# Rescheduling the per-batch software pipeline across all four compute engines, centred on the second WKV branch and the Q/K/V projections

A Trainium2 kernel in raw Bass, reviewed for correctness before it was run.

## The reference

~~~python
import numpy as np
import jax
import jax.numpy as jnp
def _softmax(x, axis=-1):
    return jax.nn.softmax(x, axis=axis)
def _gelu(x):
    return jax.nn.gelu(x, approximate=True)
def _silu(x):
    return jax.nn.silu(x)
def _sigmoid(x):
    return jax.nn.sigmoid(x)
def _layernorm(x, axis=-1, eps=1e-05):
    m = jnp.mean(x, axis=axis, keepdims=True)
    v = jnp.var(x, axis=axis, keepdims=True)
    return (x - m) / jnp.sqrt(v + eps)
def _scatter_add(tgt, idx, src, axis=0):
    return tgt.at[idx].add(src)
def _segment_sum(src, seg, n):
    return jax.ops.segment_sum(src, seg, n)
kernel_name = 'mk_adaln_attn_ffn_d1_seqx_r8_682e4a'
def setup_inputs(seed: int=0):
    np.random.seed(seed)
    _w = jnp.asarray
    def _rec_inputs():
        import jax
        import jax.numpy as jnp
        _rk = jax.random.key(seed)
        x = -0.000125 + 0.9999 * jax.random.normal(jax.random.fold_in(_rk, 1), (4, 256, 256), jnp.float32)
        _lenS = 256 - jax.random.randint(jax.random.fold_in(_rk, 7), (4,), 0, max(1, 256 // 4) + 1, jnp.int32)
        _lenS2 = 256 - jax.random.randint(jax.random.fold_in(_rk, 8), (4,), 0, max(1, 256 // 4) + 1, jnp.int32)
        fside_BxSxS_0 = -1.52775e-05 + 0.999936 * jax.random.normal(jax.random.fold_in(_rk, 11), (4, 256, 256), jnp.float32)
        cond_512 = -5.03954e-05 + 1.00559 * jax.random.normal(jax.random.fold_in(_rk, 12), (4, 64), jnp.float32)
        return (x, fside_BxSxS_0, cond_512)
    x, fside_BxSxS_0, cond_512 = _rec_inputs()
    def _L0_cond_setup():
        import jax, jax.numpy as jnp
        from jax import lax
        import numpy as np
        B, T, C, TD = (8, 256, 256, 64)
        def _bi_wkv(r, k, v, w, u, time_emb):
            tf = jax.nn.sigmoid(jnp.sum(time_emb, axis=-1))[:, None, None]
            decay = jnp.exp(-jnp.exp(w.astype(jnp.float32)))[None, :] * (0.5 + 0.5 * tf[:, :, 0])
            kf = k.astype(jnp.float32)
            vf = v.astype(jnp.float32)
            ek = jnp.exp(jnp.minimum(kf, 30.0))
            ekv = ek * vf
            def step(carry, x):
                a, b = carry
                ekv_t, ek_t = x
                a = a * decay + ekv_t
                b = b * decay + ek_t
                return ((a, b), (a, b))
            ekv_t = jnp.swapaxes(ekv, 0, 1)
            ek_t = jnp.swapaxes(ek, 0, 1)
            init = (jnp.zeros_like(decay), jnp.zeros_like(decay))
            _, (nf, df) = lax.scan(step, init, (ekv_t, ek_t))
            _, (nb, db) = lax.scan(step, init, (ekv_t, ek_t), reverse=True)
            nf = jnp.swapaxes(nf, 0, 1)
            df = jnp.swapaxes(df, 0, 1)
            nb = jnp.swapaxes(nb, 0, 1)
            db = jnp.swapaxes(db, 0, 1)
            euk = jnp.exp(jnp.minimum(u.astype(jnp.float32)[None, None, :] + kf, 30.0))
            num = nf + nb - ekv + euk * vf
            den = df + db - ek + euk
            base = jax.nn.sigmoid(r.astype(jnp.float32)) * (num / jnp.maximum(den, 1e-08))
            out = base * (0.8 + 0.2 * tf)
            return out.astype(r.dtype)
        key = jax.random.key(seed)
        ks = jax.random.split(key, 6)
        return {'r': jax.random.normal(ks[0], (B, T, C), dtype=jnp.float32), 'k': jax.random.normal(ks[1], (B, T, C), dtype=jnp.float32), 'v': jax.random.normal(ks[2], (B, T, C), dtype=jnp.float32), 'w': jax.random.normal(ks[3], (C,), dtype=jnp.float32), 'u': jax.random.normal(ks[4], (C,), dtype=jnp.float32), 'time_emb': jax.random.normal(ks[5], (B, TD), dtype=jnp.float32)}
    _L0_cond_all = _L0_cond_setup()
    _L0_cond_in = {k: v for k, v in _L0_cond_all.items() if k in ('w', 'u')}
    del _L0_cond_all
    def _L0_attn_setup():
        import jax, jax.numpy as jnp
        import numpy as np
        import math
        D_MODEL = 256
        NUM_HEADS = 16
        HEAD_DIM = D_MODEL // NUM_HEADS
        key = jax.random.key(seed)
        k_x, k_wqkv, k_bqkv, k_wo, k_bo = jax.random.split(key, 5)
        B, S = (2, 256)
        scale = 1.0 / math.sqrt(D_MODEL)
        return {'x': jax.random.normal(k_x, (B, S, D_MODEL), dtype=jnp.float32), 'w_qkv': jax.random.normal(k_wqkv, (3 * D_MODEL, D_MODEL), dtype=jnp.float32) * scale, 'b_qkv': jax.random.normal(k_bqkv, (3 * D_MODEL,), dtype=jnp.float32) * 0.01, 'w_out': jax.random.normal(k_wo, (D_MODEL, D_MODEL), dtype=jnp.float32) * scale, 'b_out': jax.random.normal(k_bo, (D_MODEL,), dtype=jnp.float32) * 0.01}
    _L0_attn_all = _L0_attn_setup()
    _L0_attn_in = {k: v for k, v in _L0_attn_all.items() if k in ('w_qkv', 'b_qkv', 'w_out', 'b_out')}
    del _L0_attn_all
    def _L0_cond2_setup():
        import jax, jax.numpy as jnp
        from jax import lax
        import numpy as np
        B, T, C, TD = (8, 256, 256, 64)
        def _bi_wkv(r, k, v, w, u, time_emb):
            tf = jax.nn.sigmoid(jnp.sum(time_emb, axis=-1))[:, None, None]
            decay = jnp.exp(-jnp.exp(w.astype(jnp.float32)))[None, :] * (0.5 + 0.5 * tf[:, :, 0])
            kf = k.astype(jnp.float32)
            vf = v.astype(jnp.float32)
            ek = jnp.exp(jnp.minimum(kf, 30.0))
            ekv = ek * vf
            def step(carry, x):
                a, b = carry
                ekv_t, ek_t = x
                a = a * decay + ekv_t
                b = b * decay + ek_t
                return ((a, b), (a, b))
            ekv_t = jnp.swapaxes(ekv, 0, 1)
            ek_t = jnp.swapaxes(ek, 0, 1)
            init = (jnp.zeros_like(decay), jnp.zeros_like(decay))
            _, (nf, df) = lax.scan(step, init, (ekv_t, ek_t))
            _, (nb, db) = lax.scan(step, init, (ekv_t, ek_t), reverse=True)
            nf = jnp.swapaxes(nf, 0, 1)
            df = jnp.swapaxes(df, 0, 1)
            nb = jnp.swapaxes(nb, 0, 1)
            db = jnp.swapaxes(db, 0, 1)
            euk = jnp.exp(jnp.minimum(u.astype(jnp.float32)[None, None, :] + kf, 30.0))
            num = nf + nb - ekv + euk * vf
            den = df + db - ek + euk
            base = jax.nn.sigmoid(r.astype(jnp.float32)) * (num / jnp.maximum(den, 1e-08))
            out = base * (0.8 + 0.2 * tf)
            return out.astype(r.dtype)
        key = jax.random.key(seed)
        ks = jax.random.split(key, 6)
        return {'r': jax.random.normal(ks[0], (B, T, C), dtype=jnp.float32), 'k': jax.random.normal(ks[1], (B, T, C), dtype=jnp.float32), 'v': jax.random.normal(ks[2], (B, T, C), dtype=jnp.float32), 'w': jax.random.normal(ks[3], (C,), dtype=jnp.float32), 'u': jax.random.normal(ks[4], (C,), dtype=jnp.float32), 'time_emb': jax.random.normal(ks[5], (B, TD), dtype=jnp.float32)}
    _L0_cond2_all = _L0_cond2_setup()
    _L0_cond2_in = {k: v for k, v in _L0_cond2_all.items() if k in ('w', 'u')}
    del _L0_cond2_all
    def _L0_ffn_setup():
        import jax, jax.numpy as jnp
        import numpy as np
        D_MODEL = 256
        D_EXPERT = 1024
        EPS = 1e-08
        def ternary_quant(w):
            scale = jnp.mean(jnp.abs(w)) + EPS
            q = jnp.clip(jnp.round(w / scale), -1.0, 1.0) * scale
            return w + jax.lax.stop_gradient(q - w)
        key = jax.random.key(seed)
        k_x, k_up, k_gate, k_down = jax.random.split(key, 4)
        std_in = 1.0 / np.sqrt(D_MODEL)
        std_exp = 1.0 / np.sqrt(D_EXPERT)
        return {'x': jax.random.normal(k_x, (4, 256, D_MODEL), dtype=jnp.float32), 'W_up': jax.random.normal(k_up, (D_EXPERT, D_MODEL), dtype=jnp.float32) * std_in, 'W_gate': jax.random.normal(k_gate, (D_EXPERT, D_MODEL), dtype=jnp.float32) * std_in, 'W_down': jax.random.normal(k_down, (D_MODEL, D_EXPERT), dtype=jnp.float32) * std_exp}
    _L0_ffn_all = _L0_ffn_setup()
    _L0_ffn_in = {k: v for k, v in _L0_ffn_all.items() if k in ('W_up', 'W_gate', 'W_down')}
    del _L0_ffn_all
    return {'x': x, 'fside_BxSxS_0': fside_BxSxS_0, 'cond_512': cond_512, 'L0_cond_w': _L0_cond_in['w'], 'L0_cond_u': _L0_cond_in['u'], 'L0_attn_w_qkv': _L0_attn_in['w_qkv'], 'L0_attn_b_qkv': _L0_attn_in['b_qkv'], 'L0_attn_w_out': _L0_attn_in['w_out'], 'L0_attn_b_out': _L0_attn_in['b_out'], 'L0_cond2_w': _L0_cond2_in['w'], 'L0_cond2_u': _L0_cond2_in['u'], 'L0_ffn_W_up': _L0_ffn_in['W_up'], 'L0_ffn_W_gate': _L0_ffn_in['W_gate'], 'L0_ffn_W_down': _L0_ffn_in['W_down']}
def reference(x, fside_BxSxS_0, cond_512, L0_cond_w, L0_cond_u, L0_attn_w_qkv, L0_attn_b_qkv, L0_attn_w_out, L0_attn_b_out, L0_cond2_w, L0_cond2_u, L0_ffn_W_up, L0_ffn_W_gate, L0_ffn_W_down):
    import jax
    import jax.numpy as jnp
    def _L0_cond_ref(r, k, v, w, u, time_emb):
        import jax, jax.numpy as jnp
        from jax import lax
        import numpy as np
        B, T, C, TD = (8, 256, 256, 64)
        def _bi_wkv(r, k, v, w, u, time_emb):
            tf = jax.nn.sigmoid(jnp.sum(time_emb, axis=-1))[:, None, None]
            decay = jnp.exp(-jnp.exp(w.astype(jnp.float32)))[None, :] * (0.5 + 0.5 * tf[:, :, 0])
            kf = k.astype(jnp.float32)
            vf = v.astype(jnp.float32)
            ek = jnp.exp(jnp.minimum(kf, 30.0))
            ekv = ek * vf
            def step(carry, x):
                a, b = carry
                ekv_t, ek_t = x
                a = a * decay + ekv_t
                b = b * decay + ek_t
                return ((a, b), (a, b))
            ekv_t = jnp.swapaxes(ekv, 0, 1)
            ek_t = jnp.swapaxes(ek, 0, 1)
            init = (jnp.zeros_like(decay), jnp.zeros_like(decay))
            _, (nf, df) = lax.scan(step, init, (ekv_t, ek_t))
            _, (nb, db) = lax.scan(step, init, (ekv_t, ek_t), reverse=True)
            nf = jnp.swapaxes(nf, 0, 1)
            df = jnp.swapaxes(df, 0, 1)
            nb = jnp.swapaxes(nb, 0, 1)
            db = jnp.swapaxes(db, 0, 1)
            euk = jnp.exp(jnp.minimum(u.astype(jnp.float32)[None, None, :] + kf, 30.0))
            num = nf + nb - ekv + euk * vf
            den = df + db - ek + euk
            base = jax.nn.sigmoid(r.astype(jnp.float32)) * (num / jnp.maximum(den, 1e-08))
            out = base * (0.8 + 0.2 * tf)
            return out.astype(r.dtype)
        return _bi_wkv(r, k, v, w, u, time_emb)
    def _L0_attn_ref(x, w_qkv, b_qkv, w_out, b_out):
        import jax, jax.numpy as jnp
        import numpy as np
        import math
        D_MODEL = 256
        NUM_HEADS = 16
        HEAD_DIM = D_MODEL // NUM_HEADS
        B, S, D = x.shape
        H, Hd = (NUM_HEADS, HEAD_DIM)
        qkv = jnp.einsum('bsd,ed->bse', x, w_qkv) + b_qkv
        qkv = qkv.reshape(B, S, 3, H, Hd)
        q = jnp.transpose(qkv[:, :, 0], (0, 2, 1, 3))
        k = jnp.transpose(qkv[:, :, 1], (0, 2, 1, 3))
        v = jnp.transpose(qkv[:, :, 2], (0, 2, 1, 3))
        scores = jnp.einsum('bhqd,bhkd->bhqk', q, k) / math.sqrt(Hd)
        causal = jnp.triu(jnp.full((S, S), -jnp.inf, dtype=scores.dtype), k=1)
        scores = scores + causal[None, None]
        attn = jax.nn.softmax(scores, axis=-1)
        out = jnp.einsum('bhqk,bhkd->bhqd', attn, v)
        out = jnp.transpose(out, (0, 2, 1, 3)).reshape(B, S, D)
        return jnp.einsum('bsd,ed->bse', out, w_out) + b_out
    def _L0_cond2_ref(r, k, v, w, u, time_emb):
        import jax, jax.numpy as jnp
        from jax import lax
        import numpy as np
        B, T, C, TD = (8, 256, 256, 64)
        def _bi_wkv(r, k, v, w, u, time_emb):
            tf = jax.nn.sigmoid(jnp.sum(time_emb, axis=-1))[:, None, None]
            decay = jnp.exp(-jnp.exp(w.astype(jnp.float32)))[None, :] * (0.5 + 0.5 * tf[:, :, 0])
            kf = k.astype(jnp.float32)
            vf = v.astype(jnp.float32)
            ek = jnp.exp(jnp.minimum(kf, 30.0))
            ekv = ek * vf
            def step(carry, x):
                a, b = carry
                ekv_t, ek_t = x
                a = a * decay + ekv_t
                b = b * decay + ek_t
                return ((a, b), (a, b))
            ekv_t = jnp.swapaxes(ekv, 0, 1)
            ek_t = jnp.swapaxes(ek, 0, 1)
            init = (jnp.zeros_like(decay), jnp.zeros_like(decay))
            _, (nf, df) = lax.scan(step, init, (ekv_t, ek_t))
            _, (nb, db) = lax.scan(step, init, (ekv_t, ek_t), reverse=True)
            nf = jnp.swapaxes(nf, 0, 1)
            df = jnp.swapaxes(df, 0, 1)
            nb = jnp.swapaxes(nb, 0, 1)
            db = jnp.swapaxes(db, 0, 1)
            euk = jnp.exp(jnp.minimum(u.astype(jnp.float32)[None, None, :] + kf, 30.0))
            num = nf + nb - ekv + euk * vf
            den = df + db - ek + euk
            base = jax.nn.sigmoid(r.astype(jnp.float32)) * (num / jnp.maximum(den, 1e-08))
            out = base * (0.8 + 0.2 * tf)
            return out.astype(r.dtype)
        return _bi_wkv(r, k, v, w, u, time_emb)
    def _L0_ffn_ref(x, W_up, W_gate, W_down):
        import jax, jax.numpy as jnp
        import numpy as np
        D_MODEL = 256
        D_EXPERT = 1024
        EPS = 1e-08
        def ternary_quant(w):
            scale = jnp.mean(jnp.abs(w)) + EPS
            q = jnp.clip(jnp.round(w / scale), -1.0, 1.0) * scale
            return w + jax.lax.stop_gradient(q - w)
        wu = ternary_quant(W_up)
        wg = ternary_quant(W_gate)
        wd = ternary_quant(W_down)
        up = jnp.einsum('bsd,ed->bse', x, wu)
        gate = jnp.einsum('bsd,ed->bse', x, wg)
        hidden = jax.nn.silu(up) * gate
        return jnp.einsum('bse,de->bsd', hidden, wd)
    x = x + _L0_attn_ref(_L0_cond_ref(x, fside_BxSxS_0, fside_BxSxS_0, L0_cond_w, L0_cond_u, cond_512), L0_attn_w_qkv, L0_attn_b_qkv, L0_attn_w_out, L0_attn_b_out)
    x = x + _L0_ffn_ref(_L0_cond2_ref(x, fside_BxSxS_0, fside_BxSxS_0, L0_cond2_w, L0_cond2_u, cond_512), L0_ffn_W_up, L0_ffn_W_gate, L0_ffn_W_down)
    return x
_drawn_inputs = setup_inputs
def setup_inputs(seed=0):
    import zlib
    import numpy as np
    out = dict(_drawn_inputs(seed))
    spreads = {}
    factors = {'cond_512': 131.992,
     'L0_attn_b_qkv': 5.011,
     'L0_attn_b_out': 6.105,
     'L0_cond2_w': 2.97,
     'L0_cond2_u': 8.0}
    for name, (base, spread) in spreads.items():
        noise = np.random.default_rng([zlib.crc32(name.encode()), seed]).standard_normal(out[name].shape)
        drawn = base * np.exp(spread * noise) if base else spread * noise
        out[name] = jnp.asarray(drawn.astype(out[name].dtype))
    for name, factor in factors.items():
        out[name] = (out[name] * factor).astype(out[name].dtype)
    return out
~~~

## The kernel before

This version passed the check below.

Parts that the change does not touch are left out, as marked.

~~~python
from contextlib import ExitStack
import concourse.bass as bass
from concourse import mybir
from concourse.alu_op_type import AluOpType as ALU
ACT = mybir.ActivationFunctionType
AX = mybir.AxisListType
F32 = mybir.dt.float32
F16 = mybir.dt.float16
BF16 = mybir.dt.bfloat16
P = 128
B, T, C = 4, 256, 256
TD = 64
H, HD = 16, 16
E = 1024
CT = C // P
QT = T // P
ET = E // P
EG = 2
NG = ET // EG
CW = CT * T
HP = H // 2
NJ = HP // CT
NT = 6
RING = 3
HI_ACT = (0, 2, 4)
LO_POOL = (1, 3)
SOFTMAX_SCALE = HD ** -0.5
CLAMP = 30.0
DEN_MIN = 1e-8
QUANT_EPS = 1e-8
X_SCALE = 16.0
ROUND = 1.5 * 2 ** 23
MASKED = -1e30
STACK = 64
ROW_MAX = STACK - 1
HALF_ONES = 0x3C003C00
V_W, V_U, V_BQ, V_BK, V_BO, V_COLS = 0, 4, 8, 10, 12, 14
def build(nc, x_d, k_d, cond_d, vec_d, bv_d, wqkv_d, wo_d, wup_d, wgate_d, wdown_d, out_d):
    with ExitStack() as ctx:
        def sb(name, shape, dt=F32):
            return ctx.enter_context(nc.sbuf_tensor(name, shape, dt))
        def sem(name):
            return ctx.enter_context(nc.semaphore(name))
# ... lines 44 to 86 left out
        probs = sb("probs", [P, RING, 2 * 512])
        probs_hi = sb("probs_hi", [P, NT, 2 * 512], F16)
        probs_lo = sb("probs_lo", [P, NT, 2 * 512], F16)
        row_rec = sb("row_rec", [P, QT, H])
        heads = sb("heads", [P, QT, H, HD])
# ... lines 92 to 106 left out
        wide = [ctx.enter_context(nc.psum_tensor(f"wide{i}", [P, 2, 512], F32)) for i in range(2)]
        attn_ps = ctx.enter_context(nc.psum_tensor("attn_ps", [P, QT, 512], F32))
        acc_ps = ctx.enter_context(nc.psum_tensor("acc_ps", [P, CT, T], F32))
        turn_ps = ctx.enter_context(nc.psum_tensor("turn_ps", [P, CT, T], F32))
# ... lines 111 to 128 left out
        recn_done = [sem(f"recn_done{c}") for c in range(2)]
        numsig_done, wkv1_done, wkv2_done = (sem(n) for n in ("numsig_done", "wkv1_done", "wkv2_done"))
        qk_done, v_proj_done, hi_done, lo_done, v_done, stack_free, stack_in, max_row_in = (
            sem(n) for n in ("qk_done", "v_proj_done", "hi_done", "lo_done", "v_done", "stack_free", "stack_in", "max_row_in"))
# ... lines 133 to 151 left out
        HI_DVE = tuple(j for j in range(NT) if j not in HI_ACT)
        LO_DVE = tuple(j for j in range(NT) if j not in LO_POOL)
        def upto(tiles, b, j):
            return len(tiles) * b + tiles.index(j) + 1
        def after_first(b):
            return not isinstance(b, int) or b > 0
        def high_ready(engine, b, j):
            if j in HI_ACT:
                engine.wait_ge(prob_done, NT * b + j + 1)
            else:
                engine.wait_ge(probhi_dve, upto(HI_DVE, b, j))
        def low_ready(engine, b, j):
            if j in LO_POOL:
                engine.wait_ge(problo_pool, upto(LO_POOL, b, j))
            else:
                engine.wait_ge(problo_dve, upto(LO_DVE, b, j))
        SPREAD = ((0, 0), (1, 0), (0, 1))
# ... lines 169 to 201 left out
        def _(pool):
# ... lines 203 to 225 left out
            def low_hidden(b, g):
                pool.wait_ge(hidhi_done, NG * b + g + 1)
                nc.gpsimd.tensor_tensor(hid_lo[:, g % 2], hid[:, g % 2], hid_hi[:, g % 2],
                                        ALU.subtract).then_inc(hidlo_done, 1)
            def low_probs(b, j):
                high_ready(pool, b, j)
                nc.gpsimd.tensor_tensor(probs_lo[:, j, :], probs[:, j % RING, :], probs_hi[:, j, :],
# ... lines 233 to 248 left out
            nc.gpsimd.affine_select(out=identity[:, :], in_=identity[:, :], compare_op=ALU.not_equal, fill=1.0,
                                    base=0, pattern=[[-1, P]], channel_multiplier=1).then_inc(ident_made, 1)
            nc.gpsimd.affine_select(out=mask_qk[:, :], in_=mask_qk[:, :], compare_op=ALU.is_ge, fill=MASKED,
                                    base=0, pattern=[[-1, P]], channel_multiplier=1).then_inc(masks_made, 1)
            nc.gpsimd.affine_select(out=mask_kq[:, :], in_=mask_kq[:, :], compare_op=ALU.is_ge, fill=MASKED,
                                    base=0, pattern=[[1, P]], channel_multiplier=-1).then_inc(masks_made, 1)
            pool.wait_ge(ident_made, 2)
            nc.gpsimd.tensor_copy(identity_b[:, :], identity[:, :]).then_inc(ident_made, 1)
            add_extra(1, 0)
            for b in range(B):
                more = b + 1 < B
                if more:
                    pool.wait_ge(ex_exp, b + 2)
                    differences(b + 1, 0)
                    extra_products(b + 1, 0)
                    differences(b + 1, 1)
                    extra_products(b + 1, 1)
                if b:
                    low_hidden(b - 1, 0)
                if more:
                    add_extra(0, b + 1)
                if b:
                    for g in range(1, NG):
                        low_hidden(b - 1, g)
                if more:
                    gate_first(b + 1)
                    add_extra(1, b + 1)
                low_probs(b, LO_POOL[0])
                if more:
                    sums(1, b + 1)
                low_probs(b, LO_POOL[1])
            for g in range(NG):
                low_hidden(B - 1, g)
        @block.scalar
        def _(act):
            def exp_wkv(b, first=False):
                act.wait_ge(z_done, 5 * b + 5)
                if not first:
                    act.wait_ge(bwd_done[1], 4 * b)
                    act.wait_ge(fwd_extra[1], b)
                nc.scalar.activation(ek[:, 1, :], z_k[:, :], ACT.Exp)
                nc.scalar.activation(extra[:, :, 1, :], z_u[:, :, :], ACT.Exp).then_inc(ex_exp, 1)
            def first_reciprocal(c, b):
                act.wait_ge(den_done[c], b + 1)
                nc.scalar.activation(log_den[c][:, :], bwd[c][:, 1, :], ACT.Ln).then_inc(log_done[c], 1)
                act.wait_ge(log_done[c], b + 1)
                nc.scalar.activation(rec[c][:, :], log_den[c][:, :], ACT.Exp, scale=-1.0).then_inc(rec_done[c], 1)
            def high_halves(b):
                act.wait_ge(qk_done, 2 * b + 2)
                if after_first(b):
                    act.wait_ge(stack_in, 32 * len(SPREAD) * b)
                for side, bias, bank in ((0, V_BQ, acc_ps), (1, V_BK, turn_ps)):
                    for ct in range(CT):
                        hi = nc.scalar.activation(halves[:, side, 0, ct, :], bank[:, ct, :], ACT.Identity,
                                                  bias=vec[:, bias + ct:bias + ct + 1])
                hi.then_inc(hi_done, 1)
            def silus(b, e):
                act.wait_ge(ug_done, ET * b + e + 1)
                nc.scalar.activation(silu[:, e % 2], attn_ps[:, e % 2, 0:T], ACT.Silu,
                                     scale=up_scale[:, 0:1]).then_inc(silu_done, 1)
            def high_hidden(b, g):
                act.wait_ge(hid_done, ET * b + EG * (g + 1))
                if g >= 2:
                    act.wait_ge(down_done, NG * b + g - 1)
# ... lines 313 to 316 left out
            def exp_probs(b, j):
                act.wait_ge(score_t_done, NT * b + j + 1)
                if j in HI_ACT:
                    nc.scalar.activation(probs_hi[:, j, :], flat(wide[j % 2][:, :, :]), ACT.Exp, scale=SOFTMAX_SCALE)
# ... lines 321 to 324 left out
            def turned_heads(b):
                act.wait_ge(heads_turned, b + 1)
                if after_first(b):
                    act.wait_ge(proj_done, b)
                nc.scalar.activation(heads_t[:, :, :], turn_ps[:, :, :], ACT.Copy).then_inc(heads_t_done, 1)
            def sigmoid_x1(b):
                act.wait_ge(x1_done, 2 * b + 2)
                if after_first(b):
                    act.wait_ge(x2_done, b)
                nc.scalar.activation(sig_x1[:, :], flat(x_t[:, b]), ACT.Exp, scale=-1.0).then_inc(negx1_exp, 1)
                act.wait_ge(negx1_exp, b + 1)
                nc.scalar.activation(sig_x1[:, :], sig_x1[:, :], ACT.Ln, bias=1.0).then_inc(x1_log, 1)
                act.wait_ge(x1_log, b + 1)
                nc.scalar.activation(sig_x1[:, :], sig_x1[:, :], ACT.Exp, scale=-1.0).then_inc(sigx1_done, 1)
            def sigmoid_x(part, lo, hi):
                sig = sig_x[:, lo:hi, :]
                nc.scalar.activation(sig, x_t[:, lo:hi].rearrange("p b c t -> p b (c t)"), ACT.Exp,
                                     scale=-1.0).then_inc(negx_exp, 1)
                act.wait_ge(negx_exp, part + 1)
                nc.scalar.activation(sig, sig, ACT.Ln, bias=1.0).then_inc(x_log, 1)
                act.wait_ge(x_log, part + 1)
                nc.scalar.activation(sig, sig, ACT.Exp, scale=-1.0).then_inc(sigx_done, 1)
            def log_and_exp():
                nc.scalar.preload_act_table_set("natural_log_exp_and_others")
            log_and_exp()
            act.wait_ge(tsum_done, 1)
            nc.scalar.activation(exp_t[:, :], tsum[:, :], ACT.Exp, scale=-1.0).then_inc(expt_done, 1)
            nc.scalar.activation(exp_w[:, :], vec[:, V_W:V_W + 4], ACT.Exp).then_inc(expw_done, 1)
            act.wait_ge(expw_done, 1)
            nc.scalar.activation(decay_w[:, :], exp_w[:, :], ACT.Exp, scale=-1.0).then_inc(decayw_done, 1)
            exp_wkv(0, first=True)
            act.wait_ge(x_in0, 16)
            sigmoid_x(0, 0, 1)
            first_reciprocal(0, 0)
            first_reciprocal(1, 0)
            high_halves(0)
            for i in range(3):
                act.wait_ge(w_in[i], 16)
                if i:
                    act.wait_ge(abs_done, i)
                nc.scalar.activation(w_tern[i][:, :], w_raw[i][:, :], ACT.Abs,
                                     accum_out=abs_sum[:, i:i + 1]).then_inc(abs_done, 1)
            def scale_weights(i):
                act.wait_ge(inv_done, 1)
                nc.scalar.activation(w_raw[i][:, :], w_raw[i][:, :], ACT.Copy,
                                     scale=w_inv[:, i:i + 1], bias=ROUND).then_inc(scaled_done, 1)
            def step(b, ffn=True, more=True):
                if ffn:
                    turned_heads(b - 1)
                if more:
                    exp_wkv(b + 1)
                if ffn:
                    sigmoid_x1(b - 1)
                    nc.scalar.preload_act_table(ACT.Silu)
                    silus(b - 1, 0)
                minus_maxima(b)
                if ffn:
                    for e in range(1, ET):
                        silus(b - 1, e)
                        if e % EG == 0:
                            high_hidden(b - 1, e // EG - 1)
                    high_hidden(b - 1, NG - 1)
                    log_and_exp()
                for j in range(NT):
                    if not ffn and j < 3:
                        scale_weights(j)
                    exp_probs(b, j)
                    if more and j == 0:
                        first_reciprocal(0, b + 1)
                    if more and j == 4:
                        high_halves(b + 1)
                if more:
                    first_reciprocal(1, b + 1)
            act.wait_ge(x_in, 16)
            sigmoid_x(1, 1, B)
            step(0, ffn=False)
            with act.Fori(1, B - 1) as b:
                step(b)
            step(B - 1, more=False)
            turned_heads(B - 1)
            sigmoid_x1(B - 1)
            nc.scalar.preload_act_table(ACT.Silu)
            for e in range(ET):
                silus(B - 1, e)
                if e % EG == 0 and e:
                    high_hidden(B - 1, e // EG - 1)
            high_hidden(B - 1, NG - 1)
        @block.vector
        def _(dve):
            def scan(c, b, half, ct, backward):
                d = decay[:, 2 * c + ct, b, :].broadcast_to([P, T])
                src = ek[:, half, :]
                lo, hi = ct * T, (ct + 1) * T
                if backward:
                    back = slice(hi - 1, lo - 1 if lo else None, -1)
                    nc.vector.tensor_tensor_scan(bwd[c][:, half, back], d, src[:, back], 0.0,
                                                 ALU.mult, ALU.add).then_inc(bwd_done[c], 1)
                else:
                    nc.vector.tensor_tensor_scan(fwd[c][:, half, lo:hi], d, src[:, lo:hi], 0.0,
                                                 ALU.mult, ALU.add).then_inc(fwd_done[c], 1)
            def exponents(b):
                if after_first(b):
                    dve.wait_ge(ex_exp, b)
                nc.vector.tensor_scalar(z_k[:, :], flat(k_t[:, b]), CLAMP, None, ALU.min).then_inc(z_done, 1)
                for c in range(2):
                    for ct in range(CT):
                        u = vec[:, V_U + 2 * c + ct:V_U + 2 * c + ct + 1]
                        nc.vector.tensor_scalar(z_u[:, c, ct * T:(ct + 1) * T], k_t[:, b, ct, :],
                                                u, CLAMP, ALU.add, ALU.min).then_inc(z_done, 1)
            def scan_input(b):
                dve.wait_ge(ex_exp, b + 1)
                nc.vector.tensor_tensor(ek[:, 0, :], ek[:, 1, :], flat(k_t[:, b]), ALU.mult).then_inc(ekv_done, 1)
            def scans(c, b, backward):
                dve.wait_ge(ex_exp, b + 1)
                for half in (1, 0):
                    if half == 0:
                        dve.wait_ge(ekv_done, b + 1)
                    for ct in range(CT):
                        scan(c, b, half, ct, backward)
            def sums(c, b):
                dve.wait_ge(fwd_extra[c], b + 1)
                dve.wait_ge(bwd_done[c], 4 * b + 4)
                nc.vector.tensor_tensor(bwd[c][:, :, :], bwd[c][:, :, :], fwd[c][:, :, :],
                                        ALU.add).then_inc(sum_done[c], 1)
            def bound_denominator(c, b):
                dve.wait_ge(sum_done[c], b + 1)
                nc.vector.tensor_scalar(bwd[c][:, 1, :], bwd[c][:, 1, :], DEN_MIN, None,
                                        ALU.max).then_inc(den_done[c], 1)
            def divide(c, b):
                dve.wait_ge(rec_done[c], b + 1)
                nc.vector.tensor_tensor(err[c][:, :], bwd[c][:, 1, :], rec[c][:, :], ALU.mult).then_inc(err_done[c], 1)
                dve.wait_ge(err_done[c], b + 1)
                nc.vector.scalar_tensor_tensor(rec_n[c][:, :], err[c][:, :], 2.0, rec[c][:, :],
                                               ALU.subtract, ALU.mult).then_inc(recn_done[c], 1)
                dve.wait_ge(recn_done[c], b + 1)
                if c == 0:
                    dve.wait_ge(numsig_done, b + 1)
                    dve.wait_ge(v_proj_done, b)
                num = num_sig[:, :] if c == 0 else bwd[1][:, 0, :]
                out, done = (flat(wkv1[:, :, :]), wkv1_done) if c == 0 else (wkv2[:, :], wkv2_done)
                nc.vector.scalar_tensor_tensor(out, num, gain[:, c, b, :], rec_n[c][:, :],
                                               ALU.mult, ALU.mult).then_inc(done, 1)
            def low_halves(b):
                dve.wait_ge(hi_done, b + 1)
                if after_first(b):
                    dve.wait_ge(stack_in, 32 * len(SPREAD) * b)
                for side, bias, bank in ((0, V_BQ, acc_ps), (1, V_BK, turn_ps)):
# ... lines 472 to 476 left out
            def values(b):
# ... lines 478 to 482 left out
                dve.wait_ge(vsum_done, 2 * b + 2)
                if after_first(b):
                    dve.wait_ge(av_done, b)
                nc.vector.tensor_copy(v_hi[:, :, :, 0:HD], v_sb[:, :, :, :]).then_inc(vhi_done, 1)
# ... lines 487 to 489 left out
            def maxima(b, j):
                if j == 0 and after_first(b):
                    dve.wait_ge(max_turned, b)
                dve.wait_ge(score_done, NT * b + j + 1)
                if j < 2:
                    qt, pair0, per = 0, 4 * j, 4
# ... lines 496 to 500 left out
            def high_probs(b, j):
                dve.wait_ge(prob_done, NT * b + j + 1)
                nc.vector.tensor_copy(probs_hi[:, j, :], probs[:, j % RING, :]).then_inc(probhi_dve, 1)
            def low_probs(b, j):
                high_ready(dve, b, j)
                nc.vector.tensor_tensor(probs_lo[:, j, :], probs[:, j % RING, :], probs_hi[:, j, :],
                                        ALU.subtract).then_inc(problo_dve, 1)
            def normalize(b):
                dve.wait_ge(av_done, b + 1)
                dve.wait_ge(heads_turned, b)
# ... lines 511 to 522 left out
            def ffn_input(b):
# ... lines 524 to 529 left out
                nc.vector.tensor_tensor(x2_lo[:, :, :], x2[:, :, :], x2_hi[:, :, :],
                                        ALU.subtract).then_inc(x2lo_done, 1)
            def gate(b, e):
                dve.wait_ge(silu_done, ET * b + e + 1)
                g = e // EG
                if g >= 2 and e % EG == 0:
                    dve.wait_ge(hidlo_done, NG * b + g - 1)
                nc.vector.tensor_tensor(hid[:, g % 2, e % EG], silu[:, e % 2], attn_ps[:, e % 2, T:2 * T],
                                        ALU.mult).then_inc(hid_done, 1)
            def finish(b):
                dve.wait_ge(down_done, NG * (b + 1))
                nc.vector.scalar_tensor_tensor(flat(x_t[:, b]), flat(acc_ps[:, :, :]), out_scale[:, 0:1],
# ... lines 542 to 562 left out
            dve.wait_ge(gain_done, 2)
            scans(0, 0, False)
            scans(0, 0, True)
            sums(0, 0)
            bound_denominator(0, 0)
            divide(0, 0)
            scans(1, 0, False)
            scans(1, 0, True)
            sums(1, 0)
            bound_denominator(1, 0)
            low_halves(0)
            dve.wait_ge(bv_in, 16)
            dve.wait_ge(k_in, 16)
            dve.wait_ge(x_in0, 16)
            exponents(1)
            values(0)
            for j in range(NT):
                maxima(0, j)
            dve.wait_ge(abs_total, 1)
            nc.vector.tensor_scalar(w_scale[:, :], acc_ps[:, 0, 0:3], 1.0 / (C * E), QUANT_EPS,
                                    ALU.mult, ALU.add).then_inc(scale_done, 1)
            dve.wait_ge(scale_done, 1)
            nc.vector.reciprocal(w_inv[:, :], w_scale[:, :]).then_inc(inv_done, 1)
            nc.vector.tensor_scalar(up_scale[:, :], w_scale[:, 0:1], 1.0 / X_SCALE, None,
                                    ALU.mult).then_inc(scale_done, 1)
            nc.vector.tensor_tensor(gd_scale[:, :], w_scale[:, 1:2], w_scale[:, 2:3], ALU.mult).then_inc(scale_done, 1)
            dve.wait_ge(scale_done, 3)
            nc.vector.tensor_scalar(out_scale[:, :], gd_scale[:, :], 1.0 / X_SCALE, None,
                                    ALU.mult).then_inc(scale_done, 1)
            dve.wait_ge(scale_done, 4)
            def round_weights(i):
                dve.wait_ge(scaled_done, i + 1)
                nc.vector.tensor_scalar(w_tern[i][:, :], w_raw[i][:, :], -ROUND, 1.0,
                                        ALU.add, ALU.min).then_inc(round_done, 1)
                dve.wait_ge(round_done, i + 1)
                nc.vector.tensor_scalar(w_tern[i][:, :], w_tern[i][:, :], -1.0, None, ALU.max).then_inc(tern_done, 1)
            def step(b, ffn=True, more=True):
                if ffn:
                    if more:
                        exponents(b + 1)
                    normalize(b - 1)
                    values(b)
                    maxima(b, 0)
                    maxima(b, 1)
                    residual(b - 1)
                    maxima(b, 2)
                    maxima(b, 3)
                    ffn_input(b - 1)
                    maxima(b, 4)
                    maxima(b, 5)
                if more:
                    scan_input(b + 1)
                if ffn:
                    gate(b - 1, 0)
                divide(1, b)
                if ffn:
                    gate(b - 1, 1)
                    gate(b - 1, 2)
                if more:
                    scans(0, b + 1, False)
                if ffn:
                    gate(b - 1, 3)
                    gate(b - 1, 4)
                if more:
                    scans(0, b + 1, True)
                if ffn:
                    gate(b - 1, 5)
                    gate(b - 1, 6)
                if more:
                    scans(1, b + 1, False)
                if ffn:
                    gate(b - 1, 7)
                if more:
                    sums(0, b + 1)
                    bound_denominator(0, b + 1)
                for j in range(NT):
                    if j == 5 and more:
                        low_halves(b + 1)
                    if j in HI_DVE:
                        high_probs(b, j)
                    if j in LO_DVE:
                        low_probs(b, j)
                    if not ffn and j < 3:
                        round_weights(j)
                    if j == 0 and more:
                        scans(1, b + 1, True)
                    if j == 1:
                        if more:
                            divide(0, b + 1)
                        if ffn:
                            finish(b - 1)
                if more:
                    bound_denominator(1, b + 1)
            step(0, ffn=False)
            dve.wait_ge(x_in, 16)
            with dve.Fori(1, B - 1) as b:
                step(b)
            step(B - 1, more=False)
            normalize(B - 1)
            residual(B - 1)
            ffn_input(B - 1)
            for g in range(NG):
                for e in range(EG):
                    gate(B - 1, EG * g + e)
            finish(B - 1)
        @block.tensor
        def _(pe):
            def queries_keys(b):
                pe.wait_ge(wkv1_done, b + 1)
                if after_first(b):
                    pe.wait_ge(neg_done, b)
                    if not isinstance(b, int) or b > 1:
                        pe.wait_ge(y_done, b - 1)
                for side, bank in enumerate((acc_ps, turn_ps)):
                    for et in range(CT):
                        for dt in range(CT):
                            at = side * C + et * P
                            mm = nc.tensor.matmul(bank[:, et, :], wqkv[:, dt, at:at + P],
                                                  wkv1[:, dt, :], start=(et == 0 and dt == 0),
                                                  stop=(dt == CT - 1), skip_group_check=True)
                    mm.then_inc(qk_done, 1)
            def values(b):
                if after_first(b):
                    pe.wait_ge(prob_done, NT * b)
                for kt in range(QT):
                    for dt in range(CT):
                        mm = nc.tensor.matmul(wide[1][:, 0, kt * C:(kt + 1) * C], wkv1[:, dt, kt * P:(kt + 1) * P],
                                              wqkv[:, dt, 2 * C:3 * C], start=(kt == 0 and dt == 0),
                                              stop=(dt == CT - 1), skip_group_check=True)
                mm.then_inc(v_proj_done, 1)
            def up_gate(b, e):
                if e == 0:
                    pe.wait_ge(x2hi_done, b + 1)
                    pe.wait_ge(x2lo_done, b + 1)
                if e >= 2:
                    pe.wait_ge(hid_done, ET * b + e - 1)
                for w in range(2):
                    for dt in range(CT):
                        for x, half in enumerate((x2_hi, x2_lo)):
                            at = dt * E + e * P
                            mm = nc.tensor.matmul(attn_ps[:, e % 2, w * T:(w + 1) * T],
                                                  w_tern[w][:, at:at + P], half[:, dt, :],
                                                  start=(w == 0 and dt == 0 and x == 0),
                                                  stop=(dt == CT - 1 and x == 1), skip_group_check=True)
                mm.then_inc(ug_done, 1)
            def down(b, g):
                pe.wait_ge(hidhi_done, NG * b + g + 1)
                pe.wait_ge(hidlo_done, NG * b + g + 1)
                for e in range(EG):
                    for dt in range(CT):
                        for half in (hid_hi, hid_lo):
                            at = (EG * g + e) * C + dt * P
                            first = g == 0 and e == 0 and dt == 0 and half is hid_hi
                            mm = nc.tensor.matmul(acc_ps[:, dt, :], w_tern[2][:, at:at + P],
                                                  half[:, g % 2, e, :], start=first,
                                                  stop=(g == NG - 1 and e == EG - 1 and half is hid_lo),
                                                  skip_group_check=True)
                mm.then_inc(down_done, 1)
            def rows(side, a, pair, n, lo, hi):
                return stack[STACK * a:STACK * a + n, side, pair, lo:hi]
            def scores(b, j):
                if j == 0:
                    pe.wait_ge(stack_in, 32 * len(SPREAD) * (b + 1))
                if j == 1:
                    pe.wait_ge(vsum_done, 2 * (b + 1))
                if j >= 2:
                    pe.wait_ge(max_done, NT * b + j - 1)
                pair0, per, width = (4 * j, 4, P) if j < 2 else (2 * (j - 2), 2, T)
                q0 = 0 if j < 2 else P
                tile = wide[j % 2][:, :, :].rearrange("p a (q k) -> p a q k", q=per)
                for a in range(2):
                    nc.tensor.matmul(tile[:, a, :, width - P:width], identity_b[:, :],
                                     mask_qk[:, :].unsqueeze(1).broadcast_to([P, per, P]),
                                     start=True, stop=False, skip_group_check=True)
                for i in range(per):
                    for a in range(2):
                        mm = nc.tensor.matmul(tile[:, a, i, :], rows(0, a, pair0 + i, ROW_MAX, q0, q0 + P),
                                              rows(1, a, pair0 + i, ROW_MAX, 0, width),
                                              start=False, stop=True, skip_group_check=True)
                mm.then_inc(score_done, 1)
            def turn_maxima(b):
                pe.wait_ge(max_done, NT * b + NT)
                for qt in range(QT):
                    mm = nc.tensor.transpose(turn_ps[0:H, 0, qt * P:(qt + 1) * P], row_max[:, qt, :],
                                             identity[:, :])
                mm.then_inc(max_turned, 1)
            def score_t(b, j):
                pair0, per, k0, width = (2 * j, 2, 0, T) if j < 4 else (4 * (j - 4), 4, P, P)
                if j == 0:
                    pe.wait_ge(max_row_in, 16 * (b + 1))
                if j >= 2:
                    pe.wait_ge(prob_done, NT * b + j - 1)
                tile = wide[j % 2][:, :, :].rearrange("p a (s q) -> p a s q", s=per)
                for a in range(2):
                    nc.tensor.matmul(tile[:, a, :, 0:P], identity_b[:, :],
                                     mask_kq[:, :].unsqueeze(1).broadcast_to([P, per, P]),
                                     start=True, stop=False, skip_group_check=True)
                for i in range(per):
                    for a in range(2):
                        mm = nc.tensor.matmul(tile[:, a, i, :],
                                              rows(1, a, pair0 + i, STACK, k0, k0 + P),
                                              rows(0, a, pair0 + i, STACK, T - width, T),
                                              start=False, stop=True, skip_group_check=True)
                mm.then_inc(score_t_done, 1)
            def weigh(b, j):
                if j == 0:
                    pe.wait_ge(v_done, b + 1)
                    if after_first(b):
                        pe.wait_ge(hid_done, ET * b)
                high_ready(pe, b, j)
                low_ready(pe, b, j)
# ... lines 774 to 777 left out
                for i in range(2 * per):
                    h = 2 * pair0 + i
                    for qt in ((0, 1) if j < 4 else (1,)):
                        q0 = qt * P if j < 4 else 0
                        at = h * (HD + 1)
                        for p, v, n in ((hi, v_hi, HD + 1), (hi, v_lo, HD), (lo, v_hi, HD + 1)):
                            mm = nc.tensor.matmul(attn_ps[:, qt, at:at + n], p[:, i % 2, i // 2, q0:q0 + P],
                                                  v[:, kt, h, :], start=(j == 0 and h == 0 and p is hi and v is v_hi),
                                                  stop=(p is lo and (qt == 0 or j >= 4)), skip_group_check=True)
                if j == NT - 3:
                    mm.then_inc(stack_free, 1)
                if j == NT - 1:
                    mm.then_inc(av_done, 1)
            def turn_heads(b):
# ... lines 792 to 797 left out
                mm.then_inc(heads_turned, 1)
            def project(b):
                pe.wait_ge(heads_t_done, b + 1)
                if after_first(b):
                    pe.wait_ge(y_done, b)
                for et in range(CT):
                    for dt in range(CT):
                        mm = nc.tensor.matmul(acc_ps[:, et, :], wo[:, dt, et * P:(et + 1) * P], heads_t[:, dt, :],
                                              start=(et == 0 and dt == 0), stop=(dt == CT - 1),
                                              skip_group_check=True)
                mm.then_inc(proj_done, 1)
            pe.wait_ge(wqkv_in, 16)
            queries_keys(0)
            values(0)
            pe.wait_ge(ident_made, 3)
            pe.wait_ge(masks_made, 2)
            for j in range(NT):
                scores(0, j)
            turn_maxima(0)
            pe.wait_ge(abs_done, 3)
            nc.tensor.matmul(acc_ps[:, 0, 0:3], ones[:, :], abs_sum[:, :], start=True, stop=True).then_inc(abs_total, 1)
            pe.wait_ge(v_ones, 1)
            def step(b, ffn=True, more=True):
                if ffn:
                    turn_heads(b - 1)
                    scores(b, 0)
                    scores(b, 1)
                    project(b - 1)
                    for j in range(2, NT):
                        scores(b, j)
                    up_gate(b - 1, 0)
                    turn_maxima(b)
                    for e in range(1, ET):
                        up_gate(b - 1, e)
                        if e in (5, 7):
                            down(b - 1, e // EG - 2)
                score_t(b, 0)
                score_t(b, 1)
                if ffn:
                    down(b - 1, 2)
                    down(b - 1, 3)
                score_t(b, 2)
                weigh(b, 0)
                score_t(b, 3)
                weigh(b, 1)
                score_t(b, 4)
                if more:
                    queries_keys(b + 1)
                weigh(b, 2)
                score_t(b, 5)
                for j in range(3, NT):
                    weigh(b, j)
                if more:
                    values(b + 1)
            step(0, ffn=False)
            pe.wait_ge(wo_in, 16)
            pe.wait_ge(tern_done, 3)
            with pe.Fori(1, B - 1) as b:
                step(b)
            step(B - 1, more=False)
            turn_heads(B - 1)
            project(B - 1)
            for e in range(ET):
                up_gate(B - 1, e)
                if e >= 3 and e % EG:
                    down(B - 1, e // EG - 1)
            down(B - 1, NG - 1)
def kernel(x, fside_BxSxS_0, cond_512, L0_cond_w, L0_cond_u, L0_attn_w_qkv, L0_attn_b_qkv, L0_attn_w_out,
           L0_attn_b_out, L0_cond2_w, L0_cond2_u, L0_ffn_W_up, L0_ffn_W_gate, L0_ffn_W_down):
    import numpy as np
    import concourse.bacc as bacc
    from concourse.bass_utils import run_bass_kernel_spmd
    def tiles_first(a):
        a = np.asarray(a)
        return np.ascontiguousarray(a.reshape(a.shape[0] // P, P, -1).transpose(1, 0, 2))
    def tokens(a):
        return np.ascontiguousarray(np.asarray(a).reshape(B, T, CT, P).transpose(3, 0, 2, 1))
    ct, a, i, j = np.meshgrid(np.arange(CT), np.arange(2), np.arange(HD), np.arange(NJ), indexing="ij")
    order = ((2 * CT * j + 2 * ct + a) * HD + i).reshape(-1)
    order = np.concatenate([order, C + order, 2 * C + np.arange(C)])
    bias = np.asarray(L0_attn_b_qkv)[order].reshape(3, C)
# ... lines 879 to 891 left out
    }
    nc = bacc.Bacc("TRN2", target_bir_lowering=False, num_devices=1)
    aps = [nc.dram_tensor(n, a.shape, mybir.dt.from_np(a.dtype), kind="ExternalInput").ap()
           for n, a in arrays.items()]
    out = nc.dram_tensor("out_d", (P, B, CT, T), F32, kind="ExternalOutput").ap()
# ... lines 897 to 901 left out
~~~

## The change

The change reorders work inside the per-batch step so that the softmax-weighting path gets its operands sooner and the second WKV branch fills gaps later in the step. The reciprocal and division of that branch move from the previous step's tail and the middle of the FFN gates into the probability loop of their own batch, with its scans placed around them. A new wait on `wkv2_done` keeps the backward scan off `bwd[1]` until the division has consumed it. On the tensor engine the output projection and a second up/gate tile come earlier, and the next batch's Q/K and V projections are slotted between the weighting matmuls.

~~~diff
--- before.py
+++ after.py
@@ -271,13 +271,13 @@
                     for g in range(1, NG):
                         low_hidden(b - 1, g)
                 if more:
                     gate_first(b + 1)
+                for j in LO_POOL:
+                    low_probs(b, j)
+                if more:
                     add_extra(1, b + 1)
-                low_probs(b, LO_POOL[0])
-                if more:
                     sums(1, b + 1)
-                low_probs(b, LO_POOL[1])
             for g in range(NG):
                 low_hidden(B - 1, g)
         @block.scalar
         def _(act):
@@ -355,9 +355,8 @@
             exp_wkv(0, first=True)
             act.wait_ge(x_in0, 16)
             sigmoid_x(0, 0, 1)
             first_reciprocal(0, 0)
-            first_reciprocal(1, 0)
             high_halves(0)
             for i in range(3):
                 act.wait_ge(w_in[i], 16)
                 if i:
@@ -390,12 +389,12 @@
                         scale_weights(j)
                     exp_probs(b, j)
                     if more and j == 0:
                         first_reciprocal(0, b + 1)
-                    if more and j == 4:
-                        high_halves(b + 1)
-                if more:
-                    first_reciprocal(1, b + 1)
+                    if j == 2:
+                        first_reciprocal(1, b)
+                if more:
+                    high_halves(b + 1)
             act.wait_ge(x_in, 16)
             sigmoid_x(1, 1, B)
             step(0, ffn=False)
             with act.Fori(1, B - 1) as b:
@@ -435,8 +434,10 @@
                 dve.wait_ge(ex_exp, b + 1)
                 nc.vector.tensor_tensor(ek[:, 0, :], ek[:, 1, :], flat(k_t[:, b]), ALU.mult).then_inc(ekv_done, 1)
             def scans(c, b, backward):
                 dve.wait_ge(ex_exp, b + 1)
+                if c == 1 and backward and after_first(b):
+                    dve.wait_ge(wkv2_done, b)
                 for half in (1, 0):
                     if half == 0:
                         dve.wait_ge(ekv_done, b + 1)
                     for ct in range(CT):
@@ -597,11 +598,11 @@
                 dve.wait_ge(round_done, i + 1)
                 nc.vector.tensor_scalar(w_tern[i][:, :], w_tern[i][:, :], -1.0, None, ALU.max).then_inc(tern_done, 1)
             def step(b, ffn=True, more=True):
                 if ffn:
+                    normalize(b - 1)
                     if more:
                         exponents(b + 1)
-                    normalize(b - 1)
                     values(b)
                     maxima(b, 0)
                     maxima(b, 1)
                     residual(b - 1)
@@ -609,13 +610,12 @@
                     maxima(b, 3)
                     ffn_input(b - 1)
                     maxima(b, 4)
                     maxima(b, 5)
-                if more:
-                    scan_input(b + 1)
                 if ffn:
                     gate(b - 1, 0)
-                divide(1, b)
+                if more:
+                    scan_input(b + 1)
                 if ffn:
                     gate(b - 1, 1)
                     gate(b - 1, 2)
                 if more:
@@ -627,32 +627,31 @@
                     scans(0, b + 1, True)
                 if ffn:
                     gate(b - 1, 5)
                     gate(b - 1, 6)
-                if more:
-                    scans(1, b + 1, False)
-                if ffn:
                     gate(b - 1, 7)
                 if more:
                     sums(0, b + 1)
                     bound_denominator(0, b + 1)
                 for j in range(NT):
-                    if j == 5 and more:
-                        low_halves(b + 1)
                     if j in HI_DVE:
                         high_probs(b, j)
                     if j in LO_DVE:
                         low_probs(b, j)
                     if not ffn and j < 3:
                         round_weights(j)
-                    if j == 0 and more:
+                    if j == 0 and ffn:
+                        finish(b - 1)
+                    if j == 1 and more:
+                        divide(0, b + 1)
+                    if j == 2 and more:
+                        scans(1, b + 1, False)
+                    if j == 3:
+                        divide(1, b)
+                    if j == 4 and more:
                         scans(1, b + 1, True)
-                    if j == 1:
-                        if more:
-                            divide(0, b + 1)
-                        if ffn:
-                            finish(b - 1)
-                if more:
+                if more:
+                    low_halves(b + 1)
                     bound_denominator(1, b + 1)
             step(0, ffn=False)
             dve.wait_ge(x_in, 16)
             with dve.Fori(1, B - 1) as b:
@@ -820,15 +819,15 @@
             def step(b, ffn=True, more=True):
                 if ffn:
                     turn_heads(b - 1)
                     scores(b, 0)
-                    scores(b, 1)
                     project(b - 1)
-                    for j in range(2, NT):
+                    for j in range(1, NT):
                         scores(b, j)
                     up_gate(b - 1, 0)
+                    up_gate(b - 1, 1)
                     turn_maxima(b)
-                    for e in range(1, ET):
+                    for e in range(2, ET):
                         up_gate(b - 1, e)
                         if e in (5, 7):
                             down(b - 1, e // EG - 2)
                 score_t(b, 0)
@@ -840,16 +839,17 @@
                 weigh(b, 0)
                 score_t(b, 3)
                 weigh(b, 1)
                 score_t(b, 4)
-                if more:
-                    queries_keys(b + 1)
                 weigh(b, 2)
                 score_t(b, 5)
-                for j in range(3, NT):
-                    weigh(b, j)
+                if more:
+                    queries_keys(b + 1)
+                weigh(b, 3)
+                weigh(b, 4)
                 if more:
                     values(b + 1)
+                weigh(b, 5)
             step(0, ffn=False)
             pe.wait_ge(wo_in, 16)
             pe.wait_ge(tern_done, 3)
             with pe.Fori(1, B - 1) as b:
~~~

## The check

The check is the build for the chip, then a run in the instruction-level simulator with its race detector on. The run must end, and the outputs must be finite and agree with the reference within bounds. The ways it can end:

A. it passes
B. a data race: two accesses to the same memory (SBUF, PSUM or DRAM) that nothing orders, a PSUM bank conflict among them
C. a semaphore race: a wait that different increments can meet, or an increment or clear that is not ordered with a wait and can change what the wait sees
D. deadlock or hang: instructions wait on each other for ever, whether the build finds the cycle, the simulator stops, or the run times out
E. NaN or inf turns up in an output or on the way
F. wrong values: finite, but they differ from the reference by more than the check allows
G. a read of memory that was never written or still holds another tile's data, or an access out of bounds
H. the build refuses the kernel: no space, an operand or instruction that the hardware rules do not allow, or a check of the builder such as low-precision accumulation
I. the chip stops the program with an error

## The review, before the run

No arithmetic changes, so the risk lies in ordering: reused buffers, reused PSUM banks, and a new wait cycle.

**`bwd[1]`, `rec[1]`, `wkv2`.** This is the most heavily changed area.
- In step b, ACT runs `first_reciprocal(1, b)` after `exp_probs(b, 2)`. It needs `den_done[1] >= b+1`, given by `bound_denominator(1, b)` at the end of the previous step, or in the prologue for b=0.
- DVE runs `divide(1, b)` at j=3 and `scans(1, b+1, True)` at j=4. The new wait becomes `wkv2_done >= b+1`, which exactly that division supplies. For `scans(1, 0, True)` the wait is skipped.
- Pool's in-place `sums(1, b+1)` follows `bwd_done[1]`, so it also follows the division.
- `rec[1]` is rewritten only after `den_done[1]`, which DVE raises after the old `divide`.
- Neither call is guarded by `more`, so the last batch gets both: four increments and four waits.
- The old `wkv2` is read by `ffn_input(b-1)`, which precedes `divide(1, b)` on DVE.

**`ek`, `extra`, `fwd[1]`.** `exp_wkv(b+1)` still waits `bwd_done[1] >= 4(b+1)` and `fwd_extra[1] >= b+1`. Both come from the last users of the old data. The forward scan reuses `fwd[1]` after `sum_done[1]` was seen in `bound_denominator(1, b)`.

**`acc_ps` and `turn_ps`.**
- `queries_keys(b+1)` waits `neg_done >= b+1` and, in the loop, `y_done >= b`. `finish(b-1)`, now at j=0, supplies the latter.
- For b+1=1 no `y_done` is needed. The `abs_total` read precedes `divide(0, 1)`, hence `wkv1_done >= 2`.
- `project(b-1)` still follows `scores(b, 0)`, whose `stack_in` wait proves both halves were read out.
- The next `turn_heads` follows `normalize`, which follows `low_halves` on DVE, which waits `hi_done`. Moving `high_halves` and `low_halves` after the loop preserves that chain.

**`wide[1]`.** `values(b+1)` now precedes `weigh(b, 5)`. Its `prob_done >= 6(b+1)` needs `exp_probs(b, 5)`. That depends on `score_t(b, 5)` and the ring slot freed by `low_probs(b, 2)`, never on `weigh(b, 5)`. The two matmul groups use different banks, so neither start flag disturbs the other (the Trainium skill, "PSUM — Partial Sum Buffer"). `v_hi` is still guarded by `av_done`.

**`wide[0]`.** `scores(b+1, 0)` waits `stack_in`, which now implies all six exponentials of batch b.

**`wkv1` and stack.** `divide(0, b+1)` waits `v_proj_done >= b+1`. `stack_free` rides on `weigh(b, 3)`, still after `score_t(b, 5)`.

**Cycle hunt within one step.**
- DVE j=0 `finish(b-1)` needs `down(b-1, 3)`. PE issues that after `score_t(b, 1)`, fed by `low_hidden(b-1, 3)`, ahead of `gate_first` on Pool.
- DVE j=1 needs `numsig_done` from `gate_first(b+1)` and `rec_done[0]`, which ACT supplies after `exp_probs(b, 0)`.
- Pool's `low_probs(b, 3)` needs `high_probs(b, 3)`. DVE reaches it without needing `add_extra(1, b+1)`.
- `add_extra(1, b+1)` then needs the j=2 scans, and `sums` needs the j=4 scans. DVE waits for `sums` only after the loop.
- PE `weigh(b, 4)` needs DVE j=4, reached after `divide(1, b)`, whose reciprocal ACT has issued.
- `high_halves(b+1)` needs `qk_done`, which PE reaches with `exp_probs(b, 3)` done.
- `up_gate(b-1, 1)` adds no wait before `turn_maxima`. `project` before `scores(b, 1)` needs ACT's `turned_heads`; its other wait, `y_done >= b-1`, is already met before that step.

**Remaining checks.**
- `probs_hi`, `probs_lo` and the ring are reused only after `score_t(b, 0)`, behind every `weigh` of the previous batch.
- The moved Ln and Exp calls stay between `log_and_exp()` and the next Silu load.
- No new buffer, shape or dtype appears.

**Least trusted place.** On Pool, `add_extra(1, b+1)` is now directly followed by `sums(1, b+1)`. Pool's `sums` is in the omitted lines. The DVE counterpart waits on `fwd_extra[c]`, and the old order would have needed the same wait, since the intervening `low_probs` does not order the two.

Chances: A 89, B 4, C 1, D 3, E 0.5, F 1.5, G 0.5, H 0.4, I 0.1.

Forecast: A

## The result

The version passed the check.

## An earlier try

An earlier version of this change failed with a data race:

~~~text
RaceCondition: Single-core race (core 0)
WRITE(bwd1) without proper synchronization with prior op READ(bwd1) which is DVE instruction #94, but this WRITE is only synchronized with DVE instructions through #93.
Prior Instruction I-752 : DVE TensorScalarPtr wait:S[recn_done1]>=1 out=[dt.float32@wkv2_set:[[512, 128], [1, 512]]] in=[dt.float32@bwd1_set:[[1024, 128], [1, 512]], dt.float32@gain_set+4:[[8, 128], [1, 1]], dt.float32@rec_n1_set:[[512, 128], [1, 512]]] op0=AluOpType.mult reverse0=False op1=AluOpType.mult reverse1=False apply_transpose=False is_tensor_scalar_addr=False is_scalar_tensor_tensor=True is_tensor_tensor_scan=False negate_second_output=False  update:S[wkv2_done]++1
Current Instruction I-759 : DVE TensorScalarPtr wait:S[ekv_done]>=2 out=[dt.float32@bwd1_set+255:[[1024, 128], [-1, 256]]] in=[dt.float32@decay_set+9:[[16, 128], [0, 256]], 0, dt.float32@ek_set+255:[[1024, 128], [-1, 256]]] op0=AluOpType.mult reverse0=False op1=AluOpType.add reverse1=False apply_transpose=False is_tensor_scalar_addr=False is_scalar_tensor_tensor=True is_tensor_tensor_scan=True negate_second_output=False  update:S[bwd_done1]++1
~~~

From that version to this one:

~~~diff
--- before.py
+++ after.py
@@ -429,18 +429,20 @@
                     for ct in range(CT):
                         u = vec[:, V_U + 2 * c + ct:V_U + 2 * c + ct + 1]
                         nc.vector.tensor_scalar(z_u[:, c, ct * T:(ct + 1) * T], k_t[:, b, ct, :],
                                                 u, CLAMP, ALU.add, ALU.min).then_inc(z_done, 1)
             def scan_input(b):
                 dve.wait_ge(ex_exp, b + 1)
                 nc.vector.tensor_tensor(ek[:, 0, :], ek[:, 1, :], flat(k_t[:, b]), ALU.mult).then_inc(ekv_done, 1)
             def scans(c, b, backward):
                 dve.wait_ge(ex_exp, b + 1)
+                if c == 1 and backward and after_first(b):
+                    dve.wait_ge(wkv2_done, b)
                 for half in (1, 0):
                     if half == 0:
                         dve.wait_ge(ekv_done, b + 1)
                     for ct in range(CT):
                         scan(c, b, half, ct, backward)
             def sums(c, b):
                 dve.wait_ge(fwd_extra[c], b + 1)
                 dve.wait_ge(bwd_done[c], 4 * b + 4)
                 nc.vector.tensor_tensor(bwd[c][:, :, :], bwd[c][:, :, :], fwd[c][:, :, :],
~~~

## Which parts matter

Each of these was run through the same check:

- the change without its part at lines 275 to 279 (from `add_extra(1, b + 1)`) of the kernel before: passed the check
- the change without its part at lines 359 to 397 (from `first_reciprocal(1, 0)`) of the kernel before: passed the check
- the change without its part at lines 439 to 603 (from `for half in (1, 0):`) of the kernel before: failed with a data race ("RaceCondition: Single-core race (core 0) / WRITE(bwd1) without proper synchronization with prior op READ(bwd1) which is DVE instruction #94, but this WRITE is only synchronized with DVE instructions through #93. / Prior Instruction I-752 : DVE TensorScalarPtr wait:S[recn_done1]>=1 out=[dt.float32@wkv2_set:[[512, 128], [1, 512]]] in=[dt.float32@bwd1_set:[[1024, 128], [1, 512]], dt.float32@gain_set+4:[[8, 128], [1, 1]], dt.float32@rec_n1_set:[[512, 128], [1, 512]]] op0=AluOpType.mult reverse0=False op1=AluOpType.mult reverse1=False apply_transpose=False is")

## Why

**The place the runs decide: `bwd[1]` on the vector engine.** `divide(1, b)` ends with `scalar_tensor_tensor(out, num, gain[:, c, b, :], rec_n[c][:, :]`, where `num` is `bwd[1][:, 0, :]`. `scans(1, b + 1, True)` overwrites `bwd[1]`. The reordering puts the division at j = 3 and the scan at j = 4 of one loop.

Between them DVE issues only `low_probs(b, 4)`. Its `high_ready` waits on `prob_done`, a semaphore that ACT raises. In step 0 of the earlier try, the detector reported DVE synchronized only through #93, while the division's read was #94. The flagged write waits `S[ekv_done]>=2` and starts at `bwd1_set+255`, so it is the first scan of half 0. Half 1 was already covered, because `divide` waits on `err_done[c]` after reading `bwd[c][:, 1, :]`.

The shipped version adds `dve.wait_ge(wkv2_done, b)` inside `scans`. For `scans(1, 1, True)` the bound is 1, which `divide(1, 0)` supplies. In general `scans(1, b + 1, True)` needs b + 1, which is the count after `divide(1, b)`.

The earlier try differs from the final version only in that wait, and it failed. Leaving out the part at lines 439 to 603, which holds that wait and the `normalize` and `exponents` swap, gave the same race.

The kernel before needed no such wait. There `sums(0, b + 1)` and `bound_denominator(0, b + 1)` lay between the division and the scan. Their waits on `bwd_done[0]` and `sum_done[0]` are met by DVE instructions issued after the division.

A bound of b + 1 in `scans(1, b, True)` would have hung. The scan precedes `bound_denominator(1, b)` in code order, and `divide(1, b)` comes after that. DVE would then wait on its own later instruction (not run).

**`rec[1]` and the counts.** ACT runs `first_reciprocal(1, b)` after `exp_probs(b, 2)`. Its `den_done[1] >= b + 1` comes from the end of the previous DVE step, or from the prologue for b = 0. Neither it nor `divide(1, b)` depends on `more`, so each runs four times. Guarding the new reciprocal call with `more` would leave the last `divide(1, B - 1)` waiting (not run). With the ACT part left out, the old placement also gives one prologue call plus three under `more`. That run passed.

**Pool order.** `low_probs` for tiles 1 and 3 now comes before `add_extra(1, b + 1)` and `sums(1, b + 1)`. The run with the old Pool order passed, so this move is not what makes the result correct.

A harmful slip would be `sums(1, b + 1)` ahead of `low_probs(b, 1)`. Pool would wait for the backward scans, which DVE issues after `low_probs(b, 4)`. That in turn needs ACT's fifth exponential, which writes the ring slot of tile 1. If the omitted lines of `exp_probs` wait for that slot, this is a cycle (not run).

**PSUM reuse.** `values(b + 1)` now precedes `weigh(b, 5)` on PE. Its wait is `prob_done >= NT * (b + 1)`, so `exp_probs(b, 5)` has left `wide[1]`. That exponential needs `score_t(b, 5)`, which PE has already issued, and does not need `weigh(b, 5)`. `queries_keys(b + 1)` still waits on `wkv1_done` and `neg_done` and, from step 1 on, on `y_done`. In the FFN steps `finish(b - 1)` runs at j = 0, before `divide(0, b + 1)` at j = 1.

**What is not settled.** The orderings of ACT, Pool and PSUM are read from the code and agree with the pass. No run isolates the PE moves or the `normalize` and `exponents` swap. Some waits are in omitted lines.

## On a chip

The simulator pass does not show whether the new schedule is faster on a chip, and it does not show whether the missing wait would really have corrupted `bwd1` there. The Trainium skill, "VectorE: DVE Perf Modes", measures stale same-engine reads after writes without a semaphore, but gives no measurement of a write after a read such as this one.

## The review in hindsight

The forecast was right. The deciding step is in the first group: "The new wait becomes `wkv2_done >= b+1`, which exactly that division supplies." It matched the bound to the increment and noted that `scans(1, 0, True)` skips the wait. The earlier try and the run without lines 439 to 603 show that this is the line the version rests on.

There is one real flaw of emphasis. The review never asked what would happen without the wait, nor why the kernel before needed none. It named Pool's `add_extra(1, b+1)` followed by `sums(1, b+1)` as the least trusted place. The run with the old Pool order passed, and the one demonstrated failure was on DVE.

## What to carry to other kernels

When a reorder brings a reader and a later writer of one buffer closer together on the same engine, list the waits that remained between them. Program order alone did not satisfy the race detector here, and the old waits that had covered the pair belonged to unrelated work that no longer lay between the two once the reorder had moved the division behind it. Attach the wait to the reader's own completion semaphore, and check its bound against that increment for the first, looped and last trips.
